# A change to a kernel

A Trainium2 kernel in raw Bass. Each change is traced through the code before it is run; then its result is given, and at the end why.

## The kernel

This version passes the check below. Parts that the changes do not touch are left out, as marked.

~~~python
from contextlib import ExitStack
import concourse.bass as bass
from concourse import mybir
ALU = mybir.AluOpType
ACT = mybir.ActivationFunctionType
F32 = mybir.dt.float32
F16 = mybir.dt.float16
U32 = mybir.dt.uint32
I32 = mybir.dt.int32
AX_X = mybir.AxisListType.X
P = 128
G = 4
Q, K, V, O = range(4)
EPS = 1e-5
X_UP = 4096.0
W_UP = 16384.0
# ... lines 17 to 31 stand in the diff
    _, S, _ = ctx_in.shape
    E = sim_matrix.shape[1]
    assert T == P and C == P and E == 16 and B % G == 0
    NG = B // G
    N = G * P
    X_LOADS = [0, G, 2 * G, B // 4, B // 2, 3 * B // 4, B]
    RSQRT_C = float(P) ** -0.5
    PAIRS = E // 2
    with ExitStack() as ctx:
        def sb(name, shape, dt=F32):
            return ctx.enter_context(nc.sbuf_tensor(name, shape, dt))
        def psum(name):
            return ctx.enter_context(nc.psum_tensor(name, [P, N], F32))
        def sem(name):
            return ctx.enter_context(nc.semaphore(name))
        x_all = sb("x_all", [P, B, C])
        ctx_g = sb("ctx_g", [S, G, C])
        w_hi = sb("w_hi", [P, 4, E, P], F16)
        w_lo = sb("w_lo", [P, 4, E, P], F16)
        stage = sb("stage", [P, 4, E, P])
# ... lines 52 to 61 stand in the diff
        iota_f = sb("iota_f", [P, E])
        minus_half = sb("minus_half", [P, G])
        plus_half = sb("plus_half", [P, E])
# ... lines 65 to 86 left out
        score_scale = sb("score_scale", [P, 1])
        out_scale = sb("out_scale", [P, 1])
# ... lines 89 to 109 left out
        x2T = sb("x2T", [P, N])
# ... lines 111 to 116 left out
        gate_e = sb("gate_e", [P, G, E])
        fb0 = sb("fb0", [P, G, E])
# ... lines 119 to 125 stand in the diff
        kT = sb("kT", [P, N])
        vT = sb("vT", [P, N])
        v_sb = sb("v_sb", [P, G, P])
        nmax_c = sb("nmax_c", [P, G])
        pc = sb("pc", [P, G, P])
        sum_c = sb("sum_c", [P, G])
# ... lines 132 to 139 stand in the diff
        m1 = psum("m1")
        x_in = [sem(f"x_in{c}") for c in range(len(X_LOADS) - 1)]
# ... lines 142 to 157 left out
        lo_done = sem("lo_done")
# ... lines 159 to 163 left out
        xnT_sb = sem("xnT_sb")
# ... lines 165 to 173 left out
        vx_sb = sem("vx_sb")
# ... lines 175 to 177 left out
        x1_done = sem("x1_done")
# ... lines 179 to 192 left out
        w_ready = sem("w_ready")
        wT_ps = sem("wT_ps")
# ... lines 195 to 213 stand in the diff
        cmax_done = sem("cmax_done")
        cexp_done = sem("cexp_done")
        rsum_c_done = sem("rsum_c_done")
        rs_d_done = sem("rs_d_done")
# ... lines 218 to 255 stand in the diff
            else:
                wait(eng, used, (E - 1) * g + e + 1)
        def before(g, e, slots):
            return (g, e - slots) if e >= slots else (g - 1, E + e - slots)
        def rows(t, g, b):
            return t[:, bass.ds(G * g + b, 1), :].rearrange("p a c -> p (a c)")
        def tok(b):
            return slice(b * P, (b + 1) * P)
        HIGH_AT = [(-1, 2), (-1, 4), (-1, 8), (0, 1)]
        LOW_AT = [(-1, 7), (-1, 9), (-1, 10), (0, 3)]
        @block.sync
        def _(sp):
# ... lines 268 to 270 left out
            def load_x(c):
                seqs = slice(X_LOADS[c], X_LOADS[c + 1])
                sp.dma_start(x_all[:, seqs, :], x_v[:, seqs, :]).then_inc(x_in[c], 16)
            load_x(0)
            sp.dma_start(ctx_g[:], c_v[:, 0:G, :]).then_inc(ctx_loaded, 16)
            sp.dma_start(wq_sb[:], Wq).then_inc(kq_in, 16)
            sp.dma_start(wk_sb[:], Wk).then_inc(kq_in, 16)
            for m, w in enumerate((q_proj, k_proj, v_proj, o_proj)):
                sp.dma_start(stage[:, m], w.rearrange("e c h -> c e h")).then_inc(proj_in[m], 16)
# ... lines 280 to 283 left out
            def load_context(g):
                sp.wait_ge(ctxT_ps, g)
                sp.dma_start(ctx_g[:], c_v[:, bass.ds(G * g, G), :]).then_inc(ctx_loaded, 16)
            def weight_rows(g):
                wait(sp, wT_sb, g + 1)
                sp.dma_start(w_rows[bass.ds(g, 1)].rearrange("a r n -> (a r) n"), wT[:]).then_inc(w_rows_in, 16)
                wait(sp, w_rows_in, 16 * g + 16)
            def spread(g, j, ring, done, full_done):
                wait(sp, full_done, E * g + 2 * (j - W_SLOTS + 1))
                src = w_rows[bass.ds(g, 1), 2 * G * j:2 * G * (j + 1), :].rearrange("a r n -> (a r n)")
                sp.dma_start(ring[:, j % W_SLOTS].rearrange("p e n -> p (e n)"),
                             src.partition_broadcast(P)).then_inc(done[j % W_SLOTS], 16)
# ... lines 296 to 314 stand in the diff
                        load_context(g1 + 1)
                    if s == 9 and has(g2):
                        weight_rows(g2)
                        for j in range(3):
# ... lines 319 to 325 stand in the diff
                    if s == 15:
                        spread_q(g2, 5)
            passes(sp, body)
            sp.wait_ge(out_stored, 16 * NG)
        @block.gpsimd
        def _(pool):
            nc.gpsimd.memset(ident[:], 0.0).then_inc(pool_set, 1)
            nc.gpsimd.memset(ones[:], 1.0)
            nc.gpsimd.memset(w_new[:], 0.0)
# ... lines 335 to 343 left out
            def first_rstd(g):
# ... lines 345 to 347 left out
                nc.gpsimd.tensor_scalar(rstd1[:], mv1[:, :, 1], EPS, None, ALU.add).then_inc(rstd1_step, 1)
# ... lines 349 to 351 left out
                nc.gpsimd.tensor_tensor(shift1[:], shift1[:], rstd1[:], ALU.mult).then_inc(rstd1_step, 1)
            def second_rstd(g):
# ... lines 354 to 356 left out
                nc.gpsimd.tensor_scalar(rstd2[:], mv2[:, :, 1], EPS, None, ALU.add).then_inc(rstd2_step, 1)
# ... lines 358 to 360 left out
                nc.gpsimd.tensor_tensor(shift2[:], shift2[:], rstd2[:], ALU.mult).then_inc(rstd2_step, 1)
            def second_norm(g):
                wait(pool, rnorm_done, g)
                nc.gpsimd.tensor_scalar(norm2[:], mv2[:, :, 1], float(C), None, ALU.mult).then_inc(norm_step, 1)
# ... lines 365 to 367 left out
                nc.gpsimd.tensor_tensor(norm2[:], norm2[:], rstd2[:], ALU.mult).then_inc(norm_step, 1)
            def zq_low(g, e):
# ... lines 370 to 397 stand in the diff
            act.dma_start(gx[:], g_xattn.partition_broadcast(P)).then_inc(small_in, 16)
            act.dma_start(gf[:], g_ffn.partition_broadcast(P)).then_inc(small_in, 16)
# ... lines 400 to 407 left out
            nc.scalar.activation(exp_0[:], tanh_f[:], ACT.Exp)
            act.wait_ge(prep_pe, 2)
            nc.scalar.activation(m_kq[:], acc[Q][:, 0:P], ACT.Copy).then_inc(m_kq_done, 1)
            nc.scalar.activation(wvT[:], acc[K][:, 0:P], ACT.Copy, scale=tanh_x[:]).then_inc(wvT_done, 1)
            def weight_high(m):
                act.wait_ge(prep_dve, 5)
                nc.scalar.activation(w_hi[:, m], stage[:, m], ACT.Copy, scale=w_up[:, m:m + 1]).then_inc(hi_done, 1)
            def zq_high(g, e):
                wait(act, zq_full_done, E * g + e + 1)
# ... lines 417 to 429 stand in the diff
                    if s == E - 1 and has(i):
                        wait(act, cscore_ps, i)
                        wait(act, v_tok_ps, i)
                        for m, dst in enumerate((qT, kT, vT)):
                            wait(act, acc_ps[m], i + 1)
                            nc.scalar.activation(dst[:], acc[m][:], ACT.Copy,
# ... lines 436 to 443 stand in the diff
                        nc.scalar.activation(v_sb[:].rearrange("p b h -> p (b h)"), m0[:],
                                             ACT.Copy).then_inc(v_tok_sb, 1)
                    if s == 1 and has(g2):
                        wait(act, rstd2_step, 3 * g2 + 3)
                        wait(act, x2T_ps, g2)
                        for b in range(G):
# ... lines 450 to 469 stand in the diff
                        for b in range(G):
                            last = nc.scalar.activation(xn[:, b, :], rows(x_all, g1, b), ACT.Identity,
                                                        bias=shift1[:, b:b + 1], scale=rstd1[:, b:b + 1])
                        last.then_inc(xn_done, 1)
                    if s == 4 and has(gc):
                        wait(act, cpT_ps, gc + 1)
                        wait(act, oT_ps, gc)
                        nc.scalar.activation(pcT[:], m1[:], ACT.Copy).then_inc(cpT_sb, 1)
                    if s == 5 and has(g1):
                        wait(act, xnT_ps, g1 + 1)
                        wait(act, xscore_ps, g1)
                        nc.scalar.activation(xnT[:], m0[:], ACT.Copy).then_inc(xnT_sb, 1)
                    if s == 5 and has(g2):
                        wait(act, gate_arg_done, g2 + 1)
                        nc.scalar.activation(gate_e[:], gate_arg[:], ACT.Exp).then_inc(gate_exp, 1)
                    if s == 6 and has(g1):
                        wait(act, ctxT_ps, g1 + 1)
                        wait(act, vx_ps, g1)
                        nc.scalar.activation(ctxT[:], m1[:, 0:G * S], ACT.Copy).then_inc(ctxT_sb, 1)
                    if s == 7 and has(g1):
# ... lines 490 to 503 stand in the diff
                        wait(act, rsum_x_done, g1)
                        for b in range(G):
                            last = nc.scalar.activation(px[:, b, :], m1[:, b * S:(b + 1) * S], ACT.Exp,
                                                        bias=nmax_x[:, b:b + 1],
                                                        accum_out=sum_x[:, b:b + 1])
                        last.then_inc(xexp_done, 1)
                    if s == 10 and has(g1):
                        wait(act, vx_ps, g1 + 1)
                        wait(act, att_ps, g1)
                        nc.scalar.activation(vx[:], m0[0:S, :], ACT.Copy).then_inc(vx_sb, 1)
                    if s == 11 and has(g2):
                        wait(act, x2T_sb, g2 + 1)
                        wait(act, zq_full_done, E * g2)
                        nc.scalar.activation(x2T_p[:], x2T[:], ACT.Copy).then_inc(x2T_moved, 1)
                    if s == 12 and has(g1):
# ... lines 519 to 525 stand in the diff
        def _(dve):
            def stats(g, src, bn, mv, done):
                for b in range(G):
                    last = nc.vector.bn_stats(bn[:, b, :], rows(src, g, b))
                last.then_inc(done, 1)
                wait(dve, done, 2 * g + 1)
                for b in range(G):
                    last = nc.vector.bn_aggr(mv[:, b, :], bn[:, b, :])
                last.then_inc(done, 1)
            def setup():
                dve.wait_ge(small_in, 16 * 5)
                nc.vector.tensor_tensor(sim_sq[:], sim_sb[:], sim_sb[:], ALU.mult).then_inc(prep_dve, 1)
# ... lines 538 to 540 left out
                nc.vector.tensor_copy(sim_sq[:], acc[V][:, 0:E]).then_inc(prep_dve, 1)
# ... lines 542 to 545 left out
            def setup_weights():
# ... lines 547 to 552 left out
                nc.vector.tensor_tensor(sn[:], sim_sb[:], sim_nrm[:], ALU.mult).then_inc(prep_dve, 1)
                dve.wait_ge(wmax_ps, 1)
                nc.vector.tensor_reduce(wmax_t[:], acc[V][0:4, 0:P], AX_X, ALU.max).then_inc(step, 1)
# ... lines 556 to 594 left out
            def gate_mask(g):
# ... lines 596 to 601 left out
                nc.vector.scalar_tensor_tensor(out=gate_arg[:], in0=logit[:], scalar=0.0,
                                               in1=gate_max[:].unsqueeze(2).broadcast_to([P, G, E]),
                                               op0=ALU.max, op1=ALU.subtract).then_inc(gate_arg_done, 1)
# ... lines 605 to 608 left out
                nc.vector.tensor_tensor(fb0[:], iota_b, top_at[:, :, 0:1].broadcast_to([P, G, E]), ALU.is_equal)
                link(nc.vector.tensor_tensor(fb1[:], iota_b, top_at[:, :, 1:2].broadcast_to([P, G, E]),
                                             ALU.is_equal), 5)
                link(nc.vector.tensor_tensor(fb0[:], fb0[:], fb1[:], ALU.add), 6)
                link(nc.vector.tensor_tensor(fb0[:], fb0[:], inactive[:].unsqueeze(2).broadcast_to([P, G, E]),
                                             ALU.mult), 7)
                link(nc.vector.scalar_tensor_tensor(out=mask[:], in0=logit[:], scalar=0.0, in1=fb0[:],
                                                    op0=ALU.is_gt, op1=ALU.add), EXP_AT)
            def gate_softmax(g):
                def link(ins, n):
                    ins.then_inc(gate_step, 1)
                    dve.wait_ge(gate_step, GATE_STEPS * g + n)
                wait(dve, gate_exp, g + 1)
# ... lines 622 to 629 stand in the diff
                if e == 0:
                    wait(dve, x2T_moved, g + 1)
                if e % 2 == 0:
                    j = e // 2
                    wait(dve, wq_in[j % W_SLOTS], 16 * (PAIRS // W_SLOTS * g + j // W_SLOTS + 1))
# ... lines 635 to 665 stand in the diff
                    weight_max(Q)
# ... lines 667 to 674 stand in the diff
                        nc.vector.tensor_reduce(nmax_c[:], m1[:].rearrange("p (b t) -> p b t", b=G), AX_X,
                                                ALU.max, negate=True).then_inc(cmax_done, 1)
                        wait(dve, cmax_done, 2 * gc + 1)
                        nc.vector.tensor_scalar(nmax_c[:], nmax_c[:], score_scale[:], None,
                                                ALU.mult).then_inc(cmax_done, 1)
                    if s == 3 and has(gc):
                        wait(dve, cexp_done, gc + 1)
                        nc.vector.reciprocal(rsum_c[:], sum_c[:]).then_inc(rsum_c_done, 1)
                    if s == 3 and has(g2):
                        wait(dve, norm_step, 3 * g2 + 3)
                        nc.vector.tensor_scalar(rnorm2[:], norm2[:], 1e-12, X_UP, ALU.max,
                                                ALU.mult).then_inc(rnorm_done, 1)
# ... lines 687 to 694 left out
                    if s == 9 and has(g1):
                        wait(dve, xscore_ps, g1 + 1)
                        wait(dve, xexp_done, g1)
                        nc.vector.tensor_reduce(nmax_x[:], m1[:, 0:G * S].rearrange("p (b t) -> p b t", b=G),
                                                AX_X, ALU.max, negate=True).then_inc(xmax_done, 1)
                    if s == 9 and first:
                        weight_max(K)
                    if s == 10 and has(g1 + 1):
                        first_stats(g1 + 1)
                    if s == 11 and has(g1):
                        wait(dve, xexp_done, g1 + 1)
# ... lines 706 to 724 stand in the diff
                        for b in range(G):
                            last = nc.vector.scalar_tensor_tensor(
                                out=rows(x_all, g1, b), in0=m1[:, tok(b)], scalar=rsum_x[:, b:b + 1],
                                in1=rows(x_all, g1, b), op0=ALU.mult, op1=ALU.add)
                        last.then_inc(x1_done, 1)
                    if s == 15 and has(g1):
                        wait(dve, x1_done, g1 + 1)
                        wait(dve, rstd2_step, 3 * g1)
                        wait(dve, norm_step, 3 * g1)
                        stats(g1, x_all, bn2, mv2, bn2_done)
# ... lines 735 to 747 stand in the diff
        def _(pe):
            pe.wait_ge(kq_in, 16 * 2)
            nc.tensor.matmul(acc[Q][:, 0:P], wk_sb[:], wq_sb[:], start=True, stop=True).then_inc(prep_pe, 1)
            pe.wait_ge(consts, 1)
            pe.wait_ge(small_in, 16 * 5)
            nc.tensor.transpose(acc[K][:, 0:P], wv_sb[:], ident[:]).then_inc(prep_pe, 1)
            pe.wait_ge(prep_dve, 1)
            nc.tensor.matmul(acc[V][:, 0:E], ones[:], sim_sq[:], start=True, stop=True).then_inc(prep_pe, 1)
            def share_weight_max():
                pe.wait_ge(wmax_done, 4)
                pe.wait_ge(prep_dve, 3)
                nc.tensor.transpose(acc[V][0:4, 0:P], wmax[:], ident[:]).then_inc(wmax_ps, 1)
                pe.wait_ge(prep_chain, 4)
# ... lines 761 to 767 stand in the diff
                wait_zq_low(pe, i, s)
                for m in (Q, K, V):
                    if s == 0:
                        wait(pe, acc_sb[m], i)
                    for n, (w, half) in enumerate(((w_hi, 0), (w_lo, 0), (w_hi, 1))):
                        last = nc.tensor.matmul(acc[m][:], w[:, m, s, :], zq[:, half, s % Z_SLOTS, :],
                                                start=(s == 0 and n == 0), stop=(s == E - 1 and n == 2))
                        if (m, n) in SMALL_AT:
                            small_product(i, s, SMALL_AT.index((m, n)))
                    if s == E - 1:
# ... lines 778 to 799 stand in the diff
                                            start=True, stop=True)
                    if b == G - 1:
                        last.then_inc(logit_ps, 1)
                if s == 9 and has(g1):
                    if b == 0:
                        wait(pe, xnT_sb, g1 + 1)
                        wait(pe, kxT_sb, g1 + 1)
                    last = nc.tensor.matmul(m1[:, b * S:(b + 1) * S], xnT[:, tok(b)],
# ... lines 808 to 816 stand in the diff
                        experts(i, s)
# ... lines 818 to 840 stand in the diff
                        for b in range(G):
                            last = nc.tensor.transpose(m0[:, tok(b)], x2[:, b, :], ident[:])
                        last.then_inc(x2T_ps, 1)
                    if s == 4 and has(gc):
                        wait(pe, cexp_done, gc + 1)
                        for b in range(G):
                            last = nc.tensor.transpose(m1[:, tok(b)], pc[:, b, :], ident[:])
                        last.then_inc(cpT_ps, 1)
                    if s == 5 and has(g1):
                        wait(pe, xn_done, g1 + 1)
                        wait(pe, logit_read, cap(i + 2))
                        for b in range(G):
                            last = nc.tensor.transpose(m0[:, tok(b)], xn[:, b, :], ident[:])
                        last.then_inc(xnT_ps, 1)
# ... lines 855 to 900 stand in the diff
                            last = nc.tensor.transpose(m1[0:S, tok(b)], px[:, b, :], ident[:])
                        last.then_inc(pxT_ps, 1)
                    if s == 14 and has(g1):
                        wait(pe, pxT_sb, g1 + 1)
                        wait(pe, vx_sb, g1 + 1)
                        for b in range(G):
# ... lines 907 to 912 stand in the diff
def kernel(**inputs):
    import numpy as _np
# ... lines 915 to 927 left out
~~~

## The check

Each version is built for the chip and then run in the instruction-level simulator with its race detector on. The run must end, and the outputs must be finite and agree with the reference within bounds. A version can fail by a data race, a semaphore race, a deadlock, NaN or inf, wrong values, a read of memory that it has not written, or a refusal by the build. The simulator fills memory that was never written with NaN and refuses most reads of bytes that still belong to an earlier tile.

## Change 1, to the kernel above

~~~diff
--- before.py
+++ after.py
@@ -17,15 +17,14 @@
 W_SLOTS = 4
 F_SLOTS = 4
 Z_SLOTS = 8
+G_SLOTS = 3
 LEAD = 4
 O_READY = 7
-O_EARLY = {8: (0,), 9: (1,), 10: (2,), 11: (3,), 12: (4,), 13: (5,), 14: (6,), 15: (7,)}
-O_LATE = {0: (8,), 1: (9,), 2: (10, 11), 3: (12, 13), 4: (14,), 5: (15,)}
-O_FIRST = 11
+Y_FIRST = 8
 GATE_STEPS = 12
 EXP_AT = 8
-Q_LOW_DVE = (0, 4, 11, 12)
-O_LOW_DVE = (1, 6, 9)
+QUAD = 4
+PAIRS_Y = 8
 def flamingo_gated_moe_attention(nc, x, ctx_in, g_xattn, g_ffn, Wk, Wq, Wv, sim_matrix, gates,
                                  q_proj, k_proj, v_proj, o_proj, out):
     B, T, C = x.shape
@@ -52,10 +51,6 @@
         zq = sb("zq", [P, 2, Z_SLOTS, N], F16)
         zq_full = sb("zq_full", [P, F_SLOTS, N])
         wq_bc = sb("wq_bc", [P, W_SLOTS, 2, N])
-        zo = stage[:, 0:2].rearrange("p m e c -> p (m e c)").bitcast(F16).rearrange(
-            "p (h k n) -> p h k n", h=2, k=Z_SLOTS)
-        wo_bc = stage[:, 2:4].rearrange("p m e c -> p (m e c)").rearrange("p (k e n) -> p k e n", k=W_SLOTS, e=2)
-        zo_full = sb("zo_full", [P, F_SLOTS, N])
         ident = sb("ident", [P, P])
         ones = sb("ones", [P, P])
         iota_i = sb("iota_i", [P, E], I32)
@@ -119,7 +114,8 @@
         fb1 = sb("fb1", [P, G, E])
         mask = sb("mask", [P, G, E])
         wsum = sb("wsum", [P, G])
-        w_new = sb("w_new", [P, 2, E, G])
+        w_new = sb("w_new", [P, G_SLOTS, 2, E, G])
+        w_out = sb("w_out", [P, 2, E, G])
         wT = sb("wT", [E * G, P])
         w_rows = nc.dram_tensor("w_rows", [NG, E * G, P], F32, kind="Internal").ap()
         qT = sb("qT", [P, N])
@@ -132,8 +128,10 @@
         rsum_c = sb("rsum_c", [P, G])
         rs_d = sb("rs_d", [P, G])
         pcT = sb("pcT", [P, N])
-        outT = sb("outT", [P, N])
-        acc = [psum("acc_q"), psum("acc_k"), psum("acc_v"), psum("acc_o")]
+        oT = sb("oT", [P, 2, 2, N], F16)
+        y_end = sb("y_end", [P, 4, QUAD, P])
+        acc = [psum("acc_q"), psum("acc_k"), psum("acc_v")]
+        y0 = psum("y0")
         x2T_p = psum("x2T_p")
         oT_p = psum("oT_p")
         m0 = psum("m0")
@@ -195,19 +193,12 @@
         wT_sb = sem("wT_sb")
         w_rows_in = sem("w_rows_in")
         wq_in = [sem(f"wq_in{k}") for k in range(W_SLOTS)]
-        wo_in = [sem(f"wo_in{k}") for k in range(W_SLOTS)]
         zq_full_done = sem("zq_full_done")
         zq_hi_done = sem("zq_hi_done")
         zq_lo_pool = sem("zq_lo_pool")
-        zq_lo_dve = sem("zq_lo_dve")
         zq_used = sem("zq_used")
-        zo_full_done = sem("zo_full_done")
-        zo_hi_done = sem("zo_hi_done")
-        zo_lo_pool = sem("zo_lo_pool")
-        zo_lo_dve = sem("zo_lo_dve")
-        zo_used = sem("zo_used")
-        acc_ps = [sem("q_ps"), sem("k_ps"), sem("v_ps"), sem("out_ps")]
-        acc_sb = [sem("q_sb"), sem("k_sb"), sem("vT_sb"), sem("outT_sb")]
+        acc_ps = [sem("q_ps"), sem("k_ps"), sem("v_ps")]
+        acc_sb = [sem("q_sb"), sem("k_sb"), sem("vT_sb")]
         v_tok_ps = sem("v_tok_ps")
         v_tok_sb = sem("v_tok_sb")
         cscore_ps = sem("cscore_ps")
@@ -218,38 +209,42 @@
         cpT_ps = sem("cpT_ps")
         cpT_sb = sem("cpT_sb")
         oT_ps = sem("oT_ps")
-        out_tok_ps = sem("out_tok_ps")
-        out_done = sem("out_done")
+        oT_hi_done = sem("oT_hi_done")
+        oT_lo_done = sem("oT_lo_done")
+        w_out_done = sem("w_out_done")
+        y_ps = sem("y_ps")
+        y_added = sem("y_added")
+        y_end_ps = sem("y_end_ps")
+        y_end_scaled = sem("y_end_scaled")
+        y_end_added = sem("y_end_added")
         block = ctx.enter_context(nc.Block())
         def wait(eng, s, count):
-            if not isinstance(count, int) or count > 0:
+            if count > 0:
                 eng.wait_ge(s, count)
         def cap(groups):
-            return min(groups, NG) if isinstance(groups, int) else groups
+            return min(groups, NG)
         def has(g):
-            return not isinstance(g, int) or 0 <= g < NG
+            return 0 <= g < NG
         def passes(eng, body):
             for i in range(-2, NG + 2):
                 body(i)
         def zq_at(i, s):
             g, e = (i, s + LEAD) if s < E - LEAD else (i + 1, s - E + LEAD)
             return [(g, e)] if has(g) else []
-        def zo_at(i, s):
-            late = [(i - 2, e) for e in O_LATE.get(s, ())] if has(i - 2) else []
-            return late + ([(i - 1, e) for e in O_EARLY.get(s, ())] if has(i - 1) else [])
-        def out_at(i, s):
-            g, e = (i - 1, s - O_FIRST) if s >= O_FIRST else (i - 2, s + E - O_FIRST)
-            return [(g, e)] if has(g) else []
-        def wait_low(eng, g, e, on_dve, pool_sem, dve_sem):
-            if e in on_dve:
-                wait(eng, dve_sem, len(on_dve) * g + on_dve.index(e) + 1)
-            else:
-                n = E - len(on_dve)
-                wait(eng, pool_sem, n * g + e - sum(d < e for d in on_dve) + 1)
+        Y_BANKS = (y0, oT_p)
+        END_Y_BANKS = ((acc[Q], acc[K]), (acc[V], x2T_p))
+        END_BANKS = ((y0, oT_p, m0, m1), (acc[Q], acc[K], acc[V], x2T_p))
+        def end_fill(g, p):
+            return g == NG - 2 and p >= PAIRS_Y // 2
+        def y_at(i, s):
+            if s % 2 == 1 or i >= NG:
+                return []
+            g, p = (i - 1, (s - Y_FIRST) // 2) if s >= Y_FIRST else (i - 2, (s + E - Y_FIRST) // 2)
+            return [(g, p)] if has(g) else []
+        def y_banks(g, p):
+            return END_Y_BANKS[p % 2] if end_fill(g, p) else Y_BANKS
         def wait_zq_low(eng, g, e):
-            wait_low(eng, g, e, Q_LOW_DVE, zq_lo_pool, zq_lo_dve)
-        def wait_zo_low(eng, g, e):
-            wait_low(eng, g, e, O_LOW_DVE, zo_lo_pool, zo_lo_dve)
+            wait(eng, zq_lo_pool, E * g + e + 1)
         def wait_used(eng, g, e, used, last):
             if e == E - 1:
                 wait(eng, last, g + 1)
@@ -296,19 +291,16 @@
             def spread_q(g, j):
                 if has(g):
                     spread(g, j, wq_bc, wq_in, zq_full_done)
-            def spread_o(g, j):
-                if has(g):
-                    if isinstance(g, int) and g == 0 and j == 0:
-                        sp.wait_ge(lo_done, 4)
-                    spread(g, j, wo_bc, wo_in, zo_full_done)
             def store(g):
-                wait(sp, out_done, g + 1)
+                if g < NG - 1:
+                    wait(sp, y_added, 8 * PAIRS_Y * (g + 1))
+                else:
+                    wait(sp, y_added, 8 * PAIRS_Y * g + 4 * PAIRS_Y)
+                    wait(sp, y_end_added, 4 * PAIRS_Y)
                 sp.dma_start(o_v[:, bass.ds(G * g, G), :], x_all[:, bass.ds(G * g, G), :]).then_inc(out_stored, 16)
             def body(i):
                 g1, g2, gc, gd = i + 2, i + 1, i - 1, i - 2
                 for s in range(E):
-                    if s % 2 == 1:
-                        spread_o(gc, s // 2)
                     if s in (2, 4):
                         spread_q(i, PAIRS - 2 + s // 4)
                     if s == 7 and has(g1 + 1):
@@ -319,7 +311,7 @@
                             spread_q(g2, j)
                     if s == 12:
                         spread_q(g2, 3)
-                    if s == 13 and has(gd):
+                    if s == 8 and has(gd):
                         store(gd)
                     if s == 14:
                         spread_q(g2, 4)
@@ -370,28 +362,31 @@
                 wait(pool, zq_hi_done, E * g + e + 1)
                 nc.gpsimd.tensor_tensor(zq[:, 1, e % Z_SLOTS, :], zq_full[:, e % F_SLOTS, :],
                                         zq[:, 0, e % Z_SLOTS, :], ALU.subtract).then_inc(zq_lo_pool, 1)
-            def zo_low(g, e):
-                wait(pool, zo_hi_done, E * g + e + 1)
-                nc.gpsimd.tensor_tensor(zo[:, 1, e % Z_SLOTS, :], zo_full[:, e % F_SLOTS, :],
-                                        zo[:, 0, e % Z_SLOTS, :], ALU.subtract).then_inc(zo_lo_pool, 1)
+            def y_end_add(k):
+                g = NG - 1
+                for j in range(QUAD):
+                    for b in range(2):
+                        n = 2 * (QUAD * k + j) + b
+                        wait(pool, y_end_scaled, 2 * k + b + 1)
+                        wait(pool, y_end_added, n - 1)
+                        nc.gpsimd.tensor_tensor(rows(x_all, g, 2 + b), y_end[:, 2 * (k % 2) + b, j, :],
+                                                rows(x_all, g, 2 + b), ALU.add).then_inc(y_end_added, 1)
             def body(i):
                 g1, g2 = i + 2, i + 1
-                if isinstance(i, int) and i == -2:
+                if i == -2:
                     first_rstd(0)
                     setup_norms()
                 for s in range(E):
                     if s == 0 and has(g2):
                         second_rstd(g2)
                     for g, e in zq_at(i, s):
-                        if e not in Q_LOW_DVE:
-                            zq_low(g, e)
-                    for g, e in zo_at(i, s):
-                        if e not in O_LOW_DVE:
-                            zo_low(g, e)
+                        zq_low(g, e)
                     if s == 1 and has(g2):
                         second_norm(g2)
                     if s == 11 and has(g1 + 1):
                         first_rstd(g1 + 1)
+                    if i == NG and s >= E - QUAD:
+                        y_end_add(s - E + QUAD)
             passes(pool, body)
         @block.scalar
         def _(act):
@@ -417,13 +412,18 @@
                 wait_used(act, *before(g, e, Z_SLOTS), zq_used, acc_ps[V])
                 nc.scalar.activation(zq[:, 0, e % Z_SLOTS, :], zq_full[:, e % F_SLOTS, :],
                                      ACT.Copy).then_inc(zq_hi_done, 1)
-            def zo_high(g, e):
-                if isinstance(g, int) and g == 0 and e == 0:
-                    act.wait_ge(lo_done, 4)
-                wait(act, zo_full_done, E * g + e + 1)
-                wait_used(act, *before(g, e, Z_SLOTS), zo_used, acc_ps[O])
-                nc.scalar.activation(zo[:, 0, e % Z_SLOTS, :], zo_full[:, e % F_SLOTS, :],
-                                     ACT.Copy).then_inc(zo_hi_done, 1)
+            def y_end_scale(k):
+                g = NG - 1
+                wait(act, w_out_done, 2 * g + 2)
+                for b in range(2):
+                    wait(act, y_end_ps, QUAD * k + 2 + b + 1)
+                    wait(act, y_end_added, 2 * QUAD * (k - 2) + 2 * QUAD)
+                    for j in range(QUAD):
+                        e = QUAD * k + j
+                        last = nc.scalar.activation(y_end[:, 2 * (k % 2) + b, j, :],
+                                                    END_BANKS[k % 2][2 + b][:, tok(j)], ACT.Copy,
+                                                    scale=w_out[:, g % 2, e, 2 + b:3 + b])
+                    last.then_inc(y_end_scaled, 1)
             def body(i):
                 g1, g2, gc, gd = i + 2, i + 1, i - 1, i - 2
                 for s in range(E):
@@ -436,8 +436,6 @@
                                                  scale=1.0 / (X_UP * W_UP)).then_inc(acc_sb[m], 1)
                     for g, e in zq_at(i, s):
                         zq_high(g, e)
-                    for g, e in zo_at(i, s):
-                        zo_high(g, e)
                     if s == 0 and has(gc):
                         wait(act, v_tok_ps, gc + 1)
                         wait(act, oT_ps, gc)
@@ -450,20 +448,20 @@
                             last = nc.scalar.activation(x2[:, b, :], rows(x_all, g2, b), ACT.Identity,
                                                         bias=shift2[:, b:b + 1], scale=rstd2[:, b:b + 1])
                         last.then_inc(x2_done, 1)
-                    if s == 2 and has(gc):
-                        wait(act, cmax_done, 2 * gc + 2)
-                        wait(act, cpT_ps, gc)
-                        wait(act, rsum_c_done, gc)
-                        for b in range(G):
-                            last = nc.scalar.activation(pc[:, b, :], m1[:, tok(b)], ACT.Exp,
-                                                        bias=nmax_c[:, b:b + 1], scale=score_scale[:],
-                                                        accum_out=sum_c[:, b:b + 1])
-                        last.then_inc(cexp_done, 1)
                     if s == 2 and has(g2):
                         wait(act, x2T_ps, g2 + 1)
                         wait(act, x2T_moved, g2)
                         wait(act, logit_ps, g2)
                         nc.scalar.activation(x2T[:], m0[:], ACT.Copy, scale=X_UP).then_inc(x2T_sb, 1)
+                    if s == 2 and has(gc):
+                        wait(act, cmax_done, 2 * gc + 2)
+                        wait(act, cpT_ps, gc)
+                        wait(act, rsum_c_done, gc)
+                        for b in range(G):
+                            last = nc.scalar.activation(pc[:, b, :], m1[:, tok(b)], ACT.Exp,
+                                                        bias=nmax_c[:, b:b + 1], scale=score_scale[:],
+                                                        accum_out=sum_c[:, b:b + 1])
+                        last.then_inc(cexp_done, 1)
                     if s == 3 and has(g1):
                         wait(act, rstd1_step, 3 * g1 + 3)
                         wait(act, xnT_ps, g1)
@@ -490,14 +488,14 @@
                         wait(act, kxT_ps, g1 + 1)
                         wait(act, xscore_ps, g1)
                         nc.scalar.activation(kxT[:], m1[:, 0:G * S], ACT.Copy, scale=RSQRT_C).then_inc(kxT_sb, 1)
+                    if s == Y_FIRST and has(gc):
+                        wait(act, oT_ps, gc + 1)
+                        wait(act, y_ps, PAIRS_Y * (gc - 1))
+                        nc.scalar.activation(oT[:, gc % 2, 0, :], oT_p[:], ACT.Copy).then_inc(oT_hi_done, 1)
                     if s == 8 and has(g2):
                         wait(act, wT_ps, g2 + 1)
                         wait(act, w_rows_in, 16 * g2)
                         nc.scalar.activation(wT[:], m0[0:E * G, 0:P], ACT.Copy).then_inc(wT_sb, 1)
-                    if s == 10 and has(gd):
-                        wait(act, acc_ps[O], gd + 1)
-                        wait(act, out_tok_ps, gd)
-                        nc.scalar.activation(outT[:], acc[O][:], ACT.Copy).then_inc(acc_sb[O], 1)
                     if s == 10 and has(g1):
                         wait(act, xmax_done, g1 + 1)
                         wait(act, pxT_ps, g1)
@@ -519,7 +517,7 @@
                         wait(act, pxT_ps, g1 + 1)
                         wait(act, att_ps, g1)
                         nc.scalar.activation(pxT[:], m1[0:S, :], ACT.Copy).then_inc(pxT_sb, 1)
-                    if isinstance(i, int) and (i, s) in HIGH_AT:
+                    if (i, s) in HIGH_AT:
                         weight_high(HIGH_AT.index((i, s)))
             passes(act, body)
         @block.vector
@@ -622,8 +620,8 @@
                 link(nc.vector.tensor_tensor(mask[:], gate_e[:], mask[:], ALU.mult), EXP_AT + 1)
                 link(nc.vector.reduce_sum(wsum[:], mask[:], AX_X), EXP_AT + 2)
                 link(nc.vector.reciprocal(wsum[:], wsum[:]), EXP_AT + 3)
-                wait(dve, wT_ps, g)
-                nc.vector.tensor_tensor(w_new[:, 0].rearrange("p e b -> p b e"), mask[:],
+                wait(dve, w_out_done, 2 * (g - G_SLOTS) + 2)
+                nc.vector.tensor_tensor(w_new[:, g % G_SLOTS, 0].rearrange("p e b -> p b e"), mask[:],
                                         wsum[:].unsqueeze(2).broadcast_to([P, G, E]), ALU.mult).then_inc(w_ready, 1)
                 dve.sem_inc(gate_step, 1)
             def zq_scale(g, e):
@@ -635,31 +633,43 @@
                 wait_zq_low(dve, *before(g, e, F_SLOTS))
                 nc.vector.tensor_tensor(zq_full[:, e % F_SLOTS, :], wq_bc[:, e // 2 % W_SLOTS, e % 2], x2T_p[:],
                                         ALU.mult).then_inc(zq_full_done, 1)
-            def zo_scale(g, e):
-                if e == 0:
-                    wait(dve, oT_ps, g + 1)
-                if e % 2 == 0:
-                    j = e // 2
-                    wait(dve, wo_in[j % W_SLOTS], 16 * (PAIRS // W_SLOTS * g + j // W_SLOTS + 1))
-                wait_zo_low(dve, *before(g, e, F_SLOTS))
-                nc.vector.tensor_tensor(zo_full[:, e % F_SLOTS, :], wo_bc[:, e // 2 % W_SLOTS, e % 2], oT_p[:],
-                                        ALU.mult).then_inc(zo_full_done, 1)
-            def zq_low(g, e):
-                wait(dve, zq_hi_done, E * g + e + 1)
-                nc.vector.tensor_tensor(zq[:, 1, e % Z_SLOTS, :], zq_full[:, e % F_SLOTS, :],
-                                        zq[:, 0, e % Z_SLOTS, :], ALU.subtract).then_inc(zq_lo_dve, 1)
-            def zo_low(g, e):
-                wait(dve, zo_hi_done, E * g + e + 1)
-                nc.vector.tensor_tensor(zo[:, 1, e % Z_SLOTS, :], zo_full[:, e % F_SLOTS, :],
-                                        zo[:, 0, e % Z_SLOTS, :], ALU.subtract).then_inc(zo_lo_dve, 1)
+            def out_weights(g):
+                wait(dve, rsum_c_done, g + 1)
+                nc.vector.tensor_scalar(rs_d[:], rsum_c[:], out_scale[:], None, ALU.mult).then_inc(w_out_done, 1)
+                wait(dve, w_out_done, 2 * g + 1)
+                wait(dve, y_added, 8 * PAIRS_Y * (g - 1))
+                nc.vector.tensor_tensor(w_out[:, g % 2], w_new[:, g % G_SLOTS, 0],
+                                        rs_d[:].unsqueeze(1).broadcast_to([P, E, G]), ALU.mult).then_inc(w_out_done, 1)
+            def oT_low(g):
+                wait(dve, oT_hi_done, g + 1)
+                nc.vector.tensor_tensor(oT[:, g % 2, 1, :], oT_p[:], oT[:, g % 2, 0, :],
+                                        ALU.subtract).then_inc(oT_lo_done, 1)
+            def y_add(g, k, seqs, banks, first):
+                for j in range(QUAD):
+                    for b, bank in zip(seqs, banks):
+                        e = QUAD * k + j
+                        wait(dve, y_added, first - 1)
+                        nc.vector.scalar_tensor_tensor(
+                            out=rows(x_all, g, b), in0=bank[:, tok(j)], scalar=w_out[:, g % 2, e, b:b + 1],
+                            in1=rows(x_all, g, b), op0=ALU.mult, op1=ALU.add).then_inc(y_added, 1)
+                        first += 1
+            def y_pair_add(g, p):
+                wait(dve, w_out_done, 2 * g + 2)
+                wait(dve, y_ps, PAIRS_Y * g + p + 1)
+                seqs = (0, 1) if p % 2 == 0 else (2, 3)
+                y_add(g, p // 2, seqs, y_banks(g, p), 8 * (PAIRS_Y * g + p))
+            def y_end_add(k):
+                g = NG - 1
+                wait(dve, w_out_done, 2 * g + 2)
+                wait(dve, y_end_ps, QUAD * k + 2)
+                y_add(g, k, (0, 1), END_BANKS[k % 2], 8 * (PAIRS_Y * g + k))
             def first_stats(g):
-                if isinstance(g, int):
-                    dve.wait_ge(x_in[max(c for c, first in enumerate(X_LOADS) if first <= g * G)], 16)
+                dve.wait_ge(x_in[max(c for c, first in enumerate(X_LOADS) if first <= g * G)], 16)
                 wait(dve, rstd1_step, 3 * g)
                 stats(g, x_all, bn1, mv1, bn1_done)
             def body(i):
                 g1, g2, gc, gd = i + 2, i + 1, i - 1, i - 2
-                first, second = isinstance(i, int) and i == -2, isinstance(i, int) and i == -1
+                first, second = i == -2, i == -1
                 if first:
                     first_stats(0)
                     setup()
@@ -667,8 +677,6 @@
                 for s in range(E):
                     for g, e in zq_at(i, s):
                         zq_scale(g, e)
-                    for g, e in zo_at(i, s):
-                        zo_scale(g, e)
                     if s == 1 and has(gc):
                         wait(dve, cscore_ps, gc + 1)
                         wait(dve, cexp_done, gc)
@@ -706,19 +714,18 @@
                         nc.vector.reciprocal(rsum_x[:], sum_x[:]).then_inc(rsum_x_done, 1)
                     if s == 11 and first:
                         weight_max(V)
-                    if s == 12 and has(gd):
-                        wait(dve, out_tok_ps, gd + 1)
-                        wait(dve, rs_d_done, gd + 1)
-                        for b in range(G):
-                            last = nc.vector.scalar_tensor_tensor(
-                                out=rows(x_all, gd, b), in0=m0[:, tok(b)], scalar=rs_d[:, b:b + 1],
-                                in1=rows(x_all, gd, b), op0=ALU.mult, op1=ALU.add)
-                        last.then_inc(out_done, 1)
-                    if s == 12 and has(gc):
-                        wait(dve, rsum_c_done, gc + 1)
-                        wait(dve, out_done, gc)
-                        nc.vector.tensor_scalar(rs_d[:], rsum_c[:], out_scale[:], None,
-                                                ALU.mult).then_inc(rs_d_done, 1)
+                    if s == O_READY and has(gc) and i < NG:
+                        out_weights(gc)
+                    if s == Y_FIRST and has(gc):
+                        oT_low(gc)
+                    for g, p in y_at(i, s - 1):
+                        y_pair_add(g, p)
+                    if i == NG and s in (1, 2, 8, 9):
+                        y_pair_add(gd, PAIRS_Y // 2 + (1, 2, 8, 9).index(s))
+                    if i == NG and s == 10:
+                        out_weights(gc)
+                    if i == NG and s >= E - QUAD:
+                        y_end_add(s - E + QUAD)
                     if s == 14 and has(g1):
                         wait(dve, att_ps, g1 + 1)
                         wait(dve, rsum_x_done, g1 + 1)
@@ -735,13 +742,7 @@
                     if s == 15 and first:
                         weight_max(O)
                         setup_weights()
-                    for g, e in zq_at(i, s):
-                        if e in Q_LOW_DVE:
-                            zq_low(g, e)
-                    for g, e in zo_at(i, s):
-                        if e in O_LOW_DVE:
-                            zo_low(g, e)
-                    if isinstance(i, int) and (i, s) in LOW_AT:
+                    if (i, s) in LOW_AT:
                         weight_low(LOW_AT.index((i, s)))
             passes(dve, body)
         @block.tensor
@@ -761,7 +762,7 @@
                 pe.wait_ge(wvT_done, 1)
                 nc.tensor.matmul(acc[K][:, 0:4], ones[0:4, :], wmax_d[:], start=True, stop=True).then_inc(wmax_ps, 1)
             def experts(i, s):
-                if isinstance(i, int) and i == 0 and s == 0:
+                if i == 0 and s == 0:
                     pe.wait_ge(lo_done, 3)
                     pe.wait_ge(wmax_ps, 2)
                     pe.wait_ge(prep_chain, 5)
@@ -778,22 +779,49 @@
                         last.then_inc(acc_ps[m], 1)
                 if s < E - 1:
                     last.then_inc(zq_used, 1)
-            def out_expert(g, e):
-                if isinstance(g, int) and g == 0 and e == 0:
-                    pe.wait_ge(lo_done, 4)
-                wait_zo_low(pe, g, e)
-                if e == 0:
-                    wait(pe, acc_sb[O], g)
-                for n, (w, half) in enumerate(((w_hi, 0), (w_lo, 0), (w_hi, 1))):
-                    last = nc.tensor.matmul(acc[O][:], w[:, O, e, :], zo[:, half, e % Z_SLOTS, :],
-                                            start=(e == 0 and n == 0), stop=(e == E - 1 and n == 2))
-                last.then_inc(acc_ps[O] if e == E - 1 else zo_used, 1)
+            def y_chunk(g, k, b, bank):
+                for n, (half, w) in enumerate(((0, w_hi), (0, w_lo), (1, w_hi))):
+                    last = nc.tensor.matmul(bank[:], oT[:, g % 2, half, tok(b)],
+                                            w[:, O, QUAD * k:QUAD * (k + 1), :].rearrange("p e c -> p (e c)"),
+                                            start=(n == 0), stop=(n == 2))
+                return last
+            def y_pair(g, p):
+                if p == 0:
+                    if g == 0:
+                        pe.wait_ge(lo_done, 4)
+                    pe.wait_ge(oT_hi_done, g + 1)
+                    pe.wait_ge(oT_lo_done, g + 1)
+                done = 8 * (PAIRS_Y * g + p)
+                if not end_fill(g, p):
+                    wait(pe, y_added, done)
+                elif p < PAIRS_Y // 2 + 2:
+                    for m in ((Q, K), (V,))[p % 2]:
+                        wait(pe, acc_sb[m], NG)
+                    wait(pe, zq_full_done, E * NG)
+                else:
+                    wait(pe, y_added, done - 8)
+                for b, bank in zip((0, 1) if p % 2 == 0 else (2, 3), y_banks(g, p)):
+                    last = y_chunk(g, p // 2, b, bank)
+                last.then_inc(y_ps, 1)
+            def y_end(k):
+                g = NG - 1
+                if k == 0:
+                    wait(pe, oT_hi_done, NG)
+                    wait(pe, oT_lo_done, NG)
+                    wait(pe, y_added, 8 * (PAIRS_Y * g - PAIRS_Y // 2))
+                elif k == 1:
+                    wait(pe, y_added, 8 * PAIRS_Y * g)
+                else:
+                    wait(pe, y_added, 8 * (PAIRS_Y * g + k - 1))
+                    wait(pe, y_end_scaled, 2 * (k - 1))
+                for b in range(G):
+                    y_chunk(g, k, b, END_BANKS[k % 2][b]).then_inc(y_end_ps, 1)
             SMALL_AT = [(Q, 1), (K, 0), (K, 2), (V, 1)]
             def small_product(i, s, b):
                 g1, g2 = i + 2, i + 1
                 if s == 4 and has(g2):
                     if b == 0:
-                        if isinstance(i, int) and i == -1:
+                        if i == -1:
                             pe.wait_ge(prep_dve, 4)
                         wait(pe, x2T_sb, g2 + 1)
                     last = nc.tensor.matmul(m0[:, b * E:(b + 1) * E], x2T[:, tok(b)], sn[:],
@@ -808,9 +836,15 @@
                                             kxT[:, b * S:(b + 1) * S], start=True, stop=True)
                     if b == G - 1:
                         last.then_inc(xscore_ps, 1)
+            def scores(g, i):
+                wait(pe, acc_sb[K], g + 1)
+                wait(pe, x1_done, cap(i + 2))
+                for b in range(G):
+                    done = nc.tensor.matmul(m1[:, tok(b)], qT[:, tok(b)], kT[:, tok(b)], start=True, stop=True)
+                done.then_inc(cscore_ps, 1)
             def body(i):
                 g1, g2, gc, gd = i + 2, i + 1, i - 1, i - 2
-                if isinstance(i, int) and i == -1:
+                if i == -1:
                     share_weight_max()
                 for s in range(E):
                     if has(i):
@@ -818,23 +852,19 @@
                     else:
                         for b in range(G):
                             small_product(i, s, b)
-                    for g, e in out_at(i, s):
-                        out_expert(g, e)
+                    end = i == NG
+                    if s == 0 and end:
+                        scores(gc, i)
                     if s == 0 and has(gc):
                         wait(pe, acc_sb[V], gc + 1)
-                        wait(pe, out_done, i - 2)
-                        if isinstance(i, int):
-                            wait(pe, vx_sb, cap(i + 2))
-                        for b in range(G):
-                            last = nc.tensor.transpose(m0[:, tok(b)], vT[:, tok(b)], ident[:])
-                        last.then_inc(v_tok_ps, 1)
-                    if s == 1 and has(gc):
-                        wait(pe, acc_sb[K], gc + 1)
-                        wait(pe, x1_done, cap(i + 2))
-                        for b in range(G):
-                            last = nc.tensor.matmul(m1[:, tok(b)], qT[:, tok(b)], kT[:, tok(b)],
-                                                    start=True, stop=True)
-                        last.then_inc(cscore_ps, 1)
+                        wait(pe, vx_sb, cap(i + 2))
+                        for b in range(G):
+                            done = nc.tensor.transpose(m0[:, tok(b)], vT[:, tok(b)], ident[:])
+                        done.then_inc(v_tok_ps, 1)
+                    if end and s < 2:
+                        y_pair(gd, PAIRS_Y // 2 + s)
+                    if s == 1 and has(gc) and not end:
+                        scores(gc, i)
                     if s == 2 and has(g2):
                         wait(pe, x2_done, g2 + 1)
                         wait(pe, v_tok_sb, cap(i))
@@ -855,46 +885,42 @@
                     if s == O_READY and has(gc):
                         wait(pe, v_tok_sb, gc + 1)
                         wait(pe, cpT_sb, gc + 1)
-                        wait(pe, zo_full_done, E * gc)
+                        wait(pe, y_added, 8 * (PAIRS_Y * gc - (PAIRS_Y // 2 if end else 0)))
                         for b in range(G):
                             last = nc.tensor.matmul(oT_p[:, tok(b)], v_sb[:, b, :], pcT[:, tok(b)],
                                                     start=True, stop=True)
                         last.then_inc(oT_ps, 1)
+                    if end and s in (8, 9):
+                        y_pair(gd, PAIRS_Y - 10 + s)
+                    if end and s >= E - QUAD:
+                        y_end(s - E + QUAD)
                     if s == 6 and has(g1):
                         wait(pe, ctx_loaded, 16 * g1 + 16)
                         wait(pe, cpT_sb, cap(i))
-                        if isinstance(i, int):
-                            wait(pe, x1_done, cap(i + 2))
+                        wait(pe, x1_done, cap(i + 2))
                         for b in range(G):
                             last = nc.tensor.transpose(m1[:, b * S:(b + 1) * S], ctx_g[:, b, :],
                                                        ident[0:S, 0:S])
                         last.then_inc(ctxT_ps, 1)
                     if s == 7 and has(g1):
-                        if isinstance(i, int) and i == -2:
+                        if i == -2:
                             pe.wait_ge(m_kq_done, 1)
                         wait(pe, ctxT_sb, g1 + 1)
                         nc.tensor.matmul(m1[:, 0:G * S], m_kq[:], ctxT[:], start=True, stop=True).then_inc(kxT_ps, 1)
                     if s == 8 and has(g2):
                         wait(pe, w_ready, g2 + 1)
                         wait(pe, xnT_sb, cap(i + 3))
-                        nc.tensor.transpose(m0[:, 0:P], w_new[:].rearrange("p h e b -> p (h e b)"),
+                        nc.tensor.transpose(m0[:, 0:P], w_new[:, g2 % G_SLOTS].rearrange("p h e b -> p (h e b)"),
                                             ident[:]).then_inc(wT_ps, 1)
                     if s == 10 and has(g1):
-                        if isinstance(i, int) and i == -2:
+                        if i == -2:
                             pe.wait_ge(wvT_done, 1)
                         wait(pe, wT_sb, cap(i + 2))
-                        if isinstance(i, int):
-                            wait(pe, xnT_sb, g1 + 1)
+                        wait(pe, xnT_sb, g1 + 1)
                         for b in range(G):
                             last = nc.tensor.matmul(m0[0:S, tok(b)], ctxT[:, b * S:(b + 1) * S], wvT[:],
                                                     start=True, stop=True)
                         last.then_inc(vx_ps, 1)
-                    if s == 12 and has(gd):
-                        wait(pe, acc_sb[O], gd + 1)
-                        wait(pe, vx_sb, cap(i + 3))
-                        for b in range(G):
-                            last = nc.tensor.transpose(m0[:, tok(b)], outT[:, tok(b)], ident[:])
-                        last.then_inc(out_tok_ps, 1)
                     if s == 12 and has(g1):
                         wait(pe, xexp_done, g1 + 1)
                         for b in range(G):
@@ -907,6 +933,8 @@
                             last = nc.tensor.matmul(m1[:, tok(b)], pxT[:, tok(b)], vx[:, tok(b)],
                                                     start=True, stop=True)
                         last.then_inc(att_ps, 1)
+                    for g, p in y_at(i, s):
+                        y_pair(g, p)
             passes(pe, body)
 _INS = ['x', 'ctx_1024', 'g_xattn', 'g_ffn', 'L0_xattn_Wk', 'L0_xattn_Wq', 'L0_xattn_Wv', 'L0_ffn_sim_matrix',
         'L0_ffn_gates', 'L0_ffn_q_proj', 'L0_ffn_k_proj', 'L0_ffn_v_proj', 'L0_ffn_o_proj']
~~~

### Trace

1. Hunks in order.
- Constants: `O_EARLY`, `O_LATE` and the low-half tables go; `G_SLOTS`, `Y_FIRST`, `QUAD`, `PAIRS_Y` arrive.
- Tiles: `zo`, `wo_bc`, `zo_full`, `outT` go; `w_new` gets three slots; `w_out`, `oT`, `y_end` arrive. PSUM `acc_o` goes and `y0` arrives.
- Semaphores: the `zo_*`, `wo_in`, `out_*` and `zq_lo_dve` ones go; `oT_hi_done`, `oT_lo_done`, `w_out_done`, `y_ps`, `y_added`, `y_end_ps`, `y_end_scaled`, `y_end_added` arrive.
- Helpers: `y_at`, `y_banks`, `end_fill`, `END_BANKS`.
- SP: `spread_o` goes; `store` waits on `y_added` and, for the last group, `y_end_added`.
- Pool: all of `zq_low`, plus `y_end_add` called at `i == NG`, s 12 to 15.
- ACT: `zo_high` becomes `y_end_scale`; two s == 2 blocks swap; the `oT` high copy arrives at s == 8; the `outT` copy goes.
- DVE: `out_weights`, `oT_low`, `y_add`, `y_pair_add`, `y_end_add`.
- PE: `y_chunk`, `y_pair`, `y_end`, `scores`; the out transposes go.

2. PSUM space. Three `acc` tiles, `y0`, `x2T_p`, `oT_p`, `m0`, `m1` make eight tiles of 512 fp32, 2 KiB each: the eight banks of a partition. SBUF changes by -8192 (`zo_full`) +1024 (`w_new`) +512 (`w_out`) +2048 (`oT` less `outT`) +8192 (`y_end`), so +3584 B per partition. B is not printed, so the total cannot be formed.

3. Do the steady pairs line up between PE and DVE? PE runs `y_at(i, s)`: at s = 8, 10, 12, 14 group i-1 with p = 0..3, at s = 0, 2, 4, 6 group i-2 with p = 4..7. DVE runs `y_at(i, s - 1)`, the same pairs one step later. Each pair has QUAD × 2 = 8 increments of `y_added`, 64 per group. PE waits `y_added` at `8 * (PAIRS_Y * g + p)`, so both banks have been read before it rewrites them. The counts agree.

4. Does `x_all` carry a read-after-write hazard in `y_add`? Instruction n waits for n-1 completions, so instruction n-2, the last on the same row, has landed. At a pair's start the rows change or were finished earlier. `first` runs on across pairs, and only DVE increments `y_added`. Ordered.

5. Bank `oT_p` serves two uses. Before i = NG the attention product waits `y_added >= 64 * gc`; at i = 3 that is 128, covering groups 0 and 1. Then `y_pair` with p = 0 waits `oT_hi_done` and `oT_lo_done` at g + 1, so ACT and DVE have both read `oT_p` before it is overwritten. Could this lock up at s = 7? DVE's p = 7 add needs only PE's s = 6 pair. No cycle there.

6. Slot reuse. `w_new` slot g % 3 is rewritten after `w_out_done >= 2 * (g - 3) + 2`. For g = 3 this is 2, which `out_weights(0)` gives at i = 1, while `gate_softmax(3)` comes later. The removed `wT_ps` wait is covered transitively: group 0's scores depend on `wq_in`, hence on `w_rows`, `wT` and the transpose. `w_out` slot g % 2 waits `64 * (g - 1)`, so group g-2's adds are finished. `oT` slot gc % 2 waits `y_ps >= 8 * (gc - 1)`, which covers group gc-2. All three close.

7. Removed wait `out_done` before the v transposes into `m0`. The out transposes went with it; the prior `m0` reader is the `vx` copy, closed by `wait(pe, vx_sb, cap(i + 2))`. At i = NG - 1 the prior reader is the `wT` copy. The experts' `wait_zq_low` for group NG - 1 follows from it through the weight DMA. At i = NG it is the `v_sb` copy, closed by `wait(pe, v_tok_sb, gc + 1)` at O_READY.

8. End fill at i = NG. Pairs p = 4 and 5 of group NG - 2 go to `acc[Q]`, `acc[K]` and `acc[V]`, `x2T_p`. PE waits `acc_sb` at NG and `zq_full_done` at 16 × NG. Pairs 6 and 7 wait `done - 8`, i.e. the pair before last. DVE adds at s = 1, 2, 8, 9 match PE's s = 0, 1, 8, 9. These banks are safe.

9. Last group, PE `y_end(k)` at s = 12..15. k = 0 waits `y_added` at 64g - 32, k = 1 at 64g with g = NG - 1; DVE reaches both. k = 2 has `wait(pe, y_added, 8 * (PAIRS_Y * g + k - 1))` = 64g + 8, given by DVE's `y_end_add(0)`, and `wait(pe, y_end_scaled, 2 * (k - 1))` = 2.

10. Who increments `y_end_scaled`? Only `last.then_inc(y_end_scaled, 1)` inside ACT's `y_end_scale`. Is that function called? Pool's body has `y_end_add(s - E + QUAD)`, DVE's has the same, and PE's has `y_end(s - E + QUAD)`. ACT's body, joined from listing and diff, runs: s == E - 1 copies, `zq_high`, s == 0, 1, 2, 2, 3, 4, 5, 5, 6, 7, Y_FIRST, 8, 10, 10, 11, 12, then `if (i, s) in HIGH_AT`, then `passes(act, body)`. None calls `y_end_scale`.

11. Could a call sit in an omitted line? The ranges marked inside the ACT body all "stand in the diff" and none is left out. The hunk offsets agree: -436 +436, -450 +448, -490 +488, -519 +517, each change of offset being explained by printed lines (two for `zo_high`, then balanced swaps). No room remains for a call.

12. Consequence. `y_end_scaled` stays 0. Pool's first `wait(pool, y_end_scaled, 2 * k + b + 1)` asks for 1 and never passes. PE stops at k = 2 asking for 2. DVE stops in `y_end_add(2)`, since `y_end_ps` stops at 8 and it asks for 10. SP's `store(NG - 1)` waits for `y_end_added` at 32, which stays 0, so `out_stored` never reaches 16 × NG. ACT's body simply ends.

13. Forecast. The steady state appears ordered, and no earlier race or illegal operand shows in the printed lines. The missing ACT call is certain on every schedule: Pool, PE, DVE and SP wait for ever in the last pass. A hang is expected, met before any comparison of outputs.

Verdict before the run: it deadlocks (chance of passing: 3 in 100).

### Result

The version deadlocked.

~~~text
DeadlockException: Deadlock detected!
simulate(): machine quiescent with 31 timeline(s) still parked — deadlock:
  core 0 I-12391: parked on SemWait { wait: SyncWait { sync_type: semaphore, id: 194, ant_name: Some("y_end_scaled"), wait_mode: sem_ge_imm, wait_value: Some(2), wait_reg: None }, receive_overhead_ns: 29 }
  core 0 I-12423: parked on SemWait { wait: SyncWait { sync_type: semaphore, id: 97, ant_name: Some("barrier_Pool_Activation_PE_DVE_SP_release"), wait_mode: sem_ge_imm, wait_value: Some(1), wait_reg: None }, receive_overhead_ns: 4 }
  core 0 I-1305: parked on SemWait { wait: SyncWait { sync_type: semaphore, id: 194, ant_name: Some("y_end_scaled"), wait_mode: sem_ge_imm, wait_value: Some(1), wait_reg: None }, receive_overhead_ns: 35 }
~~~

## Trying a fix

Steps 10 to 12 already found this fault. PE's parked wait for `y_end_scaled` at 2 is `y_end(2)`; the wait at 1 is Pool's first in `y_end_add(0)`. The third printed line is the closing barrier. ACT must call `y_end_scale` for k 0 to 3.

~~~diff
--- before.py
+++ after.py
@@ -518,4 +518,6 @@
                         wait(act, att_ps, g1)
                         nc.scalar.activation(pxT[:], m1[0:S, :], ACT.Copy).then_inc(pxT_sb, 1)
+                    if i == NG and s >= E - QUAD:
+                        y_end_scale(s - E + QUAD)
                     if (i, s) in HIGH_AT:
                         weight_high(HIGH_AT.index((i, s)))
~~~

Four calls give `y_end_scaled` its 8 increments. ACT's waits close: `y_end_ps` at 4k + 3 and 4k + 4 come from PE, and `y_end_added` at 8 and 16 for k = 2 and 3 from Pool's k = 0 and 1. Pool then reaches the 32 that `store` asks for. No tile is added. The tail after the first parked waits has never run, so a hidden race or wrong value there is the remaining risk, judged small. Chance of passing: 88 in 100.

The patched version passed the check.

The run confirms that the added calls end the deadlock and that the tail which they release agrees with the reference; the patched version was not run on a chip. The patch cures the fault: each of the two new lines is needed, no wait is changed, and nothing of the change is given up. In the first try, "The third printed line is the closing barrier" is false: the barrier stands second, and Pool's wait is the third.

## Why change 1 failed

The rule comes from the code: a `wait_ge` for a positive count needs an increment that is executed, and one inside a helper counts only if the helper is called, directly or through another helper, on a path that runs. Before the change ACT's output work was reached: the body called `zo_high` and held the `outT` copy inline. A chip would hang too (not run), since the Trainium skill's page Debugging Trainium Hangs names unsatisfiable semaphore waits as a cause.

The trace in hindsight. The forecast was right and by the real cause. Step 10 decided it by looking for the caller of the only incrementer; step 11 excluded an omitted call.

Step 12 is false in "SP's `store(NG - 1)` waits for `y_end_added` at 32": `store` first waits for `y_added` at 64g + 32, and DVE stops at 64g + 16, so SP is held there. Step 1 is false in "`out_*`" going: `out_stored` remains. Step 13 is false in "in the last pass" for Pool, PE and DVE: `range(-2, NG + 2)` ends at i = NG + 1, and these three stop at i = NG, so only SP, in `store(NG - 1)`, stops in the last pass.

Step 6 places `gate_softmax(3)` by a line not printed. Steps 3 to 9 named no second fault; the patched version has the same lines there and passed, which settles them for the simulator only.

To carry over. When a change adds a helper split over several engines, check that each engine's part is called, directly or through another helper, and that the increments which are reached, not merely defined, add up to every count that is waited for.
